# A change to a kernel

A Trainium2 kernel in raw Bass. Each change is traced through the code before it is run; then its result is given, and at the end why.

## The inputs

The reference program's inputs, by name, type and shape:

~~~text
L0_attn_x: float32 [32, 256, 128]
L0_attn_w_in: float32 [384, 128]
L0_attn_b_in: float32 [384]
L0_attn_w_out: float32 [128, 128]
L0_attn_b_out: float32 [128]
L0_ffn_router_w: float32 [64, 128]
L0_ffn_e_bias: float32 [64]
L0_ffn_Wg: float32 [64, 128, 64]
L0_ffn_Wu: float32 [64, 128, 64]
L0_ffn_Wd: float32 [64, 64, 128]
L0_ffn_SWg: float32 [128, 128]
L0_ffn_SWu: float32 [128, 128]
L0_ffn_SWd: float32 [128, 128]
L1_attn_Wq: float32 [4, 128, 128]
L1_attn_bq: float32 [4, 128]
L1_attn_Wk: float32 [4, 128, 128]
L1_attn_bk: float32 [4, 128]
L1_attn_Wv: float32 [4, 128, 128]
L1_attn_bv: float32 [4, 128]
L1_attn_Wo: float32 [4, 128, 128]
L1_attn_bo: float32 [4, 128]
L1_attn_u_bias: float32 [4, 16, 8]
L1_attn_W1: float32 [4, 512, 128]
L1_attn_b1: float32 [4, 512]
L1_attn_W2: float32 [4, 128, 512]
L1_attn_b2: float32 [4, 128]
L1_attn_ln1_w: float32 [4, 128]
L1_attn_ln1_b: float32 [4, 128]
L1_attn_ln2_w: float32 [4, 128]
L1_attn_ln2_b: float32 [4, 128]
L1_ffn_gate_w: float32 [8, 128]
L1_ffn_expert_w: float32 [8, 128, 128]
L1_ffn_expert_b: float32 [8, 128]
L1_ffn_combine_w: float32 [128, 128]
L2_attn_wq: float32 [128, 16, 8]
L2_attn_wk: float32 [128, 16, 8]
L2_attn_wv: float32 [128, 16, 8]
L2_attn_wo: float32 [128, 128]
L2_attn_omega: float32 [32, 8]
L2_attn_ln1_g: float32 [128]
L2_attn_ln1_b: float32 [128]
L2_attn_w1: float32 [128, 512]
L2_attn_b1: float32 [512]
L2_attn_w2: float32 [512, 128]
L2_attn_b2: float32 [128]
L2_attn_ln2_g: float32 [128]
L2_attn_ln2_b: float32 [128]
L2_ffn_w_gate: float32 [352, 128]
L2_ffn_w_up: float32 [352, 128]
L2_ffn_w_down: float32 [128, 352]
L3_attn_W: float32 [128, 384]
L3_attn_b: float32 [384]
L3_ffn_base_W: float32 [128, 128]
L3_ffn_base_b: float32 [128]
L3_ffn_disc_mu: float32 [8, 128]
L3_ffn_disc_sigma: float32 [8, 128]
L3_ffn_down_W: float32 [8, 128, 64]
L3_ffn_down_b: float32 [8, 64]
L3_ffn_up_W: float32 [8, 64, 128]
L3_ffn_up_b: float32 [8, 128]
L3_ffn_conv_W: float32 [8, 128, 128]
L3_ffn_conv_b: float32 [8, 128]
~~~

## The kernel

This version passes the check below. Parts that the changes do not touch are left out, as marked.

~~~python
import math
import concourse.bass as bass
from concourse import mybir
from contextlib import ExitStack
F32, BF16, I32 = mybir.dt.float32, mybir.dt.bfloat16, mybir.dt.int32
ALU = mybir.AluOpType
ACT = mybir.ActivationFunctionType
AX = mybir.AxisListType
P = 128
D = 128
SEQS, SEQ = 32, 256
TILES = SEQS * SEQ // P
QT = SEQ // P
BLK = 512
BT = BLK // P
BLOCKS = TILES // BT
HEADS, HD = 16, 8
# ... lines 18 to 21 left out
        self.eng = eng
    def link(self, ins):
        self.eng.drain()
def rows(buf, first, count):
    return buf[:, bass.ds(first, count), :]
def ln_stats(v, chain, src, stats, moments, done):
    nt = src.shape[1]
    for t in range(nt):
        ins = v.bn_stats(stats[:, t, :], src[:, t, :])
    chain.link(ins)
    for t in range(nt):
        ins = v.bn_aggr(moments[:, t, :], stats[:, t, :])
    ins.then_inc(done, 1)
def ln_rstd(g, chain, moments, veps, minus_half, rstd, eps, done, apart):
    nt = rstd.shape[1]
    g.sem_inc(apart, 1)
    chain.link(g.tensor_scalar_add(veps[:, 0:nt], moments[:, 0:nt, 1], eps))
    g.tensor_tensor(rstd[:, 0:nt], veps[:, 0:nt], minus_half[:, 0:nt], op=ALU.pow).then_inc(done, 1)
def ln_apply(v, src, moments, rstd, xn):
    for t in range(src.shape[1]):
        ins = v.tensor_scalar(xn[:, t, :], src[:, t, :], moments[:, t, 0:1], rstd[:, t:t + 1],
                              ALU.subtract, ALU.mult)
    return ins
# ... lines 45 to 47 left out
    def sb(self, name, shape, dt=F32):
        return self.stack.enter_context(self.nc.sbuf_tensor(self.tag + name, shape, dt))
    def ps(self, name, shape, dt=F32):
        return self.stack.enter_context(self.nc.psum_tensor(self.tag + name, shape, dt))
    def sem(self, names):
        made = [self.stack.enter_context(self.nc.semaphore(self.tag + n)) for n in names.split()]
        self.sems += made
        return made if len(made) > 1 else made[0]
# ... lines 56 to 59 left out
def rounds(eng, step, count, behind=False):
    step(-1, True, False, False)
    step(0, True, True, False)
    with eng.Fori(0, count - 2) as i:
        step(i + 1, True, True, behind)
    step(count - 1, False, True, behind)
    if behind:
        step(count, False, False, True)
def later(n, least):
    return not isinstance(n, int) or n >= least
# ... lines 70 to 72 left out
        stats = k.sb("stats", [P, BT, 6]); moments = k.sb("moments", [P, BT, 2])
        veps = k.sb("veps", [P, TILES]); mhalf = k.sb("mhalf", [P, TILES])
        setup, veps_done, rstd_done = k.sem("setup veps_done rstd_done")
# ... lines 76 to 81 left out
                g.tensor_tensor(core["rstd"][:, :], veps[:, :], mhalf[:, :], op=ALU.pow).then_inc(rstd_done, 1)
# ... lines 83 to 104 left out
    return v.tensor_tensor(dst, centred, wide("rstd"), op=ALU.mult)
QPART = [0, 1, 2, 0, 1, 0]
KPART = [0, 0, 0, 1, 1, 2]
def attention(nc, core, tag, store, eps, w, rel, layer=None):
# ... lines 109 to 111 left out
    W_IN = 16 * (14 if rel else 8)
    SCALE = float(HD) ** -0.5
    with ExitStack() as held:
        def sb(name, shape, dt=F32):
            return held.enter_context(nc.sbuf_tensor(tag + name, shape, dt))
        def ps(name, shape, dt=F32):
            return held.enter_context(nc.psum_tensor(tag + name, shape, dt))
        sems = []
        def sem(name):
            s = held.enter_context(nc.semaphore(tag + name))
            sems.append(s)
            return s
# ... lines 124 to 126 left out
        mhalf = sb("mhalf", [P, QT])
        maskq = sb("maskq", [P, P], BF16); maskk = sb("maskk", [P, P], BF16)
        esel = sb("esel", [P, HEADS, P], BF16)
        stats = sb("stats", [P, QT, 6]); moments = sb("moments", [P, QT, 2])
        veps = sb("veps", [P, QT]); rstd = sb("rstd", [P, QT])
        xn = sb("xn", [P, QT, D]); xnT = [sb(f"xnT{b}", [P, SEQ]) for b in range(2)]
# ... lines 133 to 144 left out
            lnw = sb("lnw", [P, 2]); u12 = sb("u12", [P, 2 * D])
# ... lines 146 to 157 left out
        AT = dict(T=ring[:, 0:SEQ], C0=bank[0], C1=bank[1], Q=pctx[:, 0:SEQ], K=ring[:, 0:SEQ],
# ... lines 159 to 185 left out
        with nc.Block() as block:
# ... lines 187 to 202 left out
                def step(n, b, half, qk, val, att, outp):
                    if not qk:
                        return
                    m = n + 2
                    sp.wait_ge(parts_done, m + 1)
                    if not isinstance(m, int) or m >= 2:
                        sp.wait_ge(pv_done, (m - 1) * GROUPS)
                    sp.dma_start(scratch[b].rearrange("c s p t -> p (c s) t"),
                                 parts[b][:, :, :, :].rearrange("p c s t -> p (c s) t")).then_inc(wrote[b], 16)
                    sp.wait_ge(wrote[b], (half + 2) * 16)
                    for c in range(6):
                        for comp, dst, part in ((0, sq[b], QPART[c]), (1, sk[b], KPART[c]),
                                                (2, sq[b], QPART[c]))[:NS]:
                            lo = c * HD + (48 if comp == 2 else 0)
                            sp.dma_start(dst[lo:lo + HD, :, :],
                                         scratch[b][comp, part].rearrange("(h r) t -> r h t", r=HD)
                                         ).then_inc(stack[b], 16)
# ... lines 220 to 384 left out
            def _(pe):
# ... lines 386 to 390 left out
                def step(n, b, half, qk, val, att, outp):
# ... lines 392 to 524 left out
                    if val:
                        pe.wait_ge(stack[vb], (half + 1 + b) * 16 * READS)
                        maxima(n + 1, vb, 0)
                    if att:
                        values(3)
                every_round(pe, step)
# ... lines 531 to 537 stand in the diff
        w1 = k.sb("w1", [P, CH * P]); w2 = k.sb("w2", [P, CH, D])
# ... lines 539 to 638 stand in the diff
        k = Held(nc, stack, tag)
        stats = k.sb("stats", [P, BT, 6]); moments = k.sb("moments", [P, BT, 2])
        veps = k.sb("veps", [P, BT]); rstd = k.sb("rstd", [P, BT]); mhalf = k.sb("mhalf", [P, BT])
        xn = k.sb("xn", [P, BT, D]); scaled = k.sb("scaled", [P, BT, D])
        gb = k.sb("gb", [P, 2, D])
        w_in, setup, apart, stats_done, rstd_done = k.sem("w_in setup apart stats_done rstd_done")
        with nc.Block() as block:
            if then == "add":
                @block.sync
                def _(sp):
                    sp.dma_start(gb[:, :, :], w.partition_broadcast(P)).then_inc(w_in, 16)
            @block.gpsimd
            def _(g):
                chain = Chain(g)
                g.memset(mhalf[:, :], -0.5).then_inc(setup, 1)
                g.wait_ge(setup, 1)
                with g.Fori(0, BLOCKS) as n:
                    g.wait_ge(stats_done, n + 1)
# ... lines 657 to 677 left out
def routed_experts(nc, core, tag, w):
    E, GR, EG, TOPK, KG = 64, 8, 8, 8, 4
    CH = E // 2
    OUT_AT, T_AT, LOGIT_AT, COEF_AT = 1, 4, 8, 29
    ROUTE_AT = 11
    with ExitStack() as stack:
# ... lines 684 to 687 left out
        stats = k.sb("stats", [P, BT, 6]); moments = k.sb("moments", [P, BT, 2])
        veps = k.sb("veps", [P, BT]); rstd = k.sb("rstd", [P, BT]); mhalf = k.sb("mhalf", [P, BT])
        xn = k.sb("xn", [P, BT, D]); nextT = k.sb("nextT", [P, BLK]); xnT = k.sb("xnT", [P, BLK])
# ... lines 691 to 695 left out
        rank = k.sb("rank", [P, BT * GR]); gmask = k.sb("gmask", [P, BT * GR])
        masked = k.sb("masked", [P, BT, E]); top = k.sb("top", [P, BT, 8]); left = k.sb("left", [P, BT, E])
        picked = k.sb("picked", [P, BT, E]); wsum = k.sb("wsum", [P, BT]); winv = k.sb("winv", [P, BT])
        coef = k.sb("coef", [P, BT, E]); crest = k.sb("crest", [P, BT, E])
# ... lines 700 to 702 left out
        silu = [k.sb(f"silu{b}", [P, BLK]) for b in range(2)]
        gated = k.sb("gated", [P, BLK]); hidden = [k.sb(f"hidden{b}", [P, BLK]) for b in range(2)]
        oT = k.sb("oT", [P, BLK])
        pG = [k.ps(f"pG{b}", [P, BLK]) for b in range(2)]; pU = [k.ps(f"pU{b}", [P, BLK]) for b in range(2)]
        pC = [k.ps(f"pC{b}", [P, BLK]) for b in range(2)]
        pO = k.ps("pO", [P, BLK]); misc = k.ps("misc", [P, BLK])
# ... lines 709 to 714 left out
        W_IN = 16 * 11
        with nc.Block() as block:
# ... lines 717 to 729 left out
                def step(n, ahead, now, back):
                    if ahead:
                        g.wait_ge(stats_done, n + 2)
                        ln_rstd(g, chain, moments, veps, mhalf, rstd, 1e-5, rstd_done, apart)
                rounds(g, step, BLOCKS, behind=True)
            @block.vector
            def _(v):
                chain = Chain(v)
                v.wait_ge(w_in, W_IN)
                def tt(out, a, b, op):
                    chain.link(v.tensor_tensor(out, a, b, op=op))
                def route(part, m):
# ... lines 742 to 754 left out
                    if part == 2:
# ... lines 756 to 758 left out
                        other = gs[:, :].rearrange("p (t o g) -> p t o g", o=1, g=GR).broadcast_to((P, BT, GR, GR))
# ... lines 760 to 883 left out
            def _(pe):
                pe.wait_ge(w_in, W_IN)
                ident, identb = core["ident"], core["identb"]
# ... lines 887 to 911 left out
                def step(n, ahead, now, back):
# ... lines 913 to 923 left out
                    for c in range(NC if now else 0):
# ... lines 925 to 927 left out
                        if ahead and c == T_AT:
                            if back:
                                pe.wait_ge(r_taken, n)
# ... lines 931 to 949 left out
                        make_T(m)
                        make_logits(m)
                        make_coef(m)
                    if back and not now:
                        make_out(n - 1)
                rounds(pe, step, BLOCKS, behind=True)
# ... lines 956 to 1177 stand in the diff
    HM = HEADS * M
    KS = float(HD) ** -0.25
    LOGM = -0.5 * math.log(M)
    row_moments(nc, core, tag + "m_", core["x"], 1e-5)
    with ExitStack() as stack:
        k = Held(nc, stack, tag)
# ... lines 1184 to 1192 left out
        pT = k.ps("pT", [P, BLK]); pF = [k.ps(f"pF{b}", [P, 2 * HM]) for b in range(2)]; pV = k.ps("pV", [P, BLK])
        pP = k.ps("pP", [P, BLK]); pK = k.ps("pK", [P, BLK])
        pN, pO = pK, pK
        (w_in, setup, wf_pe, wf_done, xn_done, t_pe, xnT_done, f_pe, sq_done,
         arg_done, ex_done, phi_done, v_done, pp_pe, phiT_done, kv_pe, kv_done, n_pe, ctx_done, c_pe, ctxT_done,
         o_pe) = k.sem(
# ... lines 1199 to 1201 left out
        W_IN = 16 * (4 + HEADS)
# ... lines 1203 to 1292 left out
                def step(n, ahead, now, back):
                    m = n + 1
                    if now:
                        act.wait_ge(pp_pe, n * QT + 1)
                        act.activation(phiT[:, 0, :], pP[:, :], ACT.Copy).then_inc(phiT_done, 1)
                    if ahead:
                        act.wait_ge(t_pe, m + 1)
                        act.activation(xnT[:, :], pT[:, 0:SEQ], ACT.Copy).then_inc(xnT_done, 1)
                    if now:
                        act.wait_ge(pp_pe, n * QT + 2)
                        act.activation(phiT[:, 1, :], pP[:, :], ACT.Copy).then_inc(phiT_done, 1)
                    if ahead:
                        lengths(m, 0)
                        exponentials(m, 0)
                        lengths(m, 1)
                    if now:
                        act.wait_ge(c_pe, n + 1)
                        act.activation(ctxT[:, :], pT[:, 0:SEQ], ACT.Copy).then_inc(ctxT_done, 1)
                    if ahead:
                        exponentials(m, 1)
# ... lines 1313 to 1385 left out
    I, B16 = 352, 16
# ... lines 1387 to 1395 left out
        xn = k.sb("xn", [P, BT, D]); xq = k.sb("xq", [P, BT, D]); xqT = k.sb("xqT", [P, BLK])
        amax = k.sb("amax", [P, WIDE // B16]); scl = k.sb("scl", [P, WIDE // B16]); inv = k.sb("inv", [P, WIDE // B16])
        mag = k.sb("mag", [P, WIDE]); low = k.sb("low", [P, WIDE]); high = k.sb("high", [P, WIDE])
        silu = [k.sb(f"silu{b}", [P, I]) for b in range(2)]
# ... lines 1400 to 1402 left out
        pT = k.ps("pT", [P, BLK])
        pG = [k.ps(f"pG{b}", [P, BLK]) for b in range(2)]; pU = [k.ps(f"pU{b}", [P, BLK]) for b in range(2)]
        pH = k.ps("pH", [P, BLK]); pO = k.ps("pO", [P, BLK])
# ... lines 1406 to 1429 left out
                def step(n, b, ahead, now, back):
                    if not ahead:
                        return
                    m, mb = n + 1, 1 - b
                    for t in range(BT):
                        g.wait_ge(silu_done, m * BT + t + 1)
                        if later(m, 2):
                            g.wait_ge(hq_done, m - 1)
                        g.sem_inc(apart, 1)
                        g.tensor_tensor(hid[mb][:, t, :], up[t % 2][:, :], silu[t % 2][:, :], op=ALU.mult
                                        ).then_inc(hid_done, 1)
# ... lines 1441 to 1564 left out
def one_head_attention(nc, core, tag, w):
    SCALE = float(D) ** -0.5
# ... lines 1567 to 1572 left out
        xn = k.sb("xn", [P, QT, D]); xnT = k.sb("xnT", [P, SEQ])
# ... lines 1574 to 1576 left out
        pT = k.ps("pT", [P, BLK]); pQ = k.ps("pQ", [P, BLK]); pK = k.ps("pK", [P, BLK]); pV = k.ps("pV", [P, BLK])
# ... lines 1578 to 1688 left out
def adapters(nc, core, tag, w):
    E, R = 8, 64
    W = R + D + D + 3
    row_moments(nc, core, tag + "m_", core["x"], 1e-5)
    with ExitStack() as stack:
# ... lines 1694 to 1699 left out
        xn = k.sb("xn", [P, QT, D]); xnT = k.sb("xnT", [P, SEQ]); sqr = k.sb("sqr", [P, SEQ])
        sum1 = k.sb("sum1", [P, 1]); sum2 = k.sb("sum2", [P, 1]); mean1 = k.sb("mean1", [P, 1])
        mean2 = k.sb("mean2", [P, 1])
        gain = k.sb("gain", [1, E]); best = k.sb("best", [1, E]); at = k.sb("at", [1, E], mybir.dt.uint32)
# ... lines 1704 to 1706 left out
        pT = k.ps("pT", [P, BLK]); pL = k.ps("pL", [P, BLK]); pB = k.ps("pB", [P, BLK]); pH = k.ps("pH", [P, BLK])
# ... lines 1708 to 1712 left out
        W_IN = 16 * 11
        DOWN, UP, CONV, BD, BU, BC = 0, R, R + D, R + 2 * D, R + 2 * D + 1, R + 2 * D + 2
        with nc.Block() as block:
# ... lines 1716 to 1798 left out
            def _(pe):
                ident = core["ident"]
                pe.wait_ge(w_in, W_IN)
                pe.wait_ge(disc_done, 1)
                def step(n, ahead, now, back):
# ... lines 1804 to 1809 left out
                    if ahead:
# ... lines 1811 to 1813 left out
                        ins.then_inc(t_pe, 1)
# ... lines 1815 to 1818 left out
                    if ahead:
# ... lines 1820 to 1822 left out
                        pe.matmul(pL[0:1, 0:E], onescol[:, :], square[:, :], start=False, stop=True).then_inc(l_pe, 1)
# ... lines 1824 to 1830 left out
                    if now:
                        pe.wait_ge(yT_done, n + 1)
                        if later(n, 1):
                            pe.wait_ge(x_done, n)
                        for t in range(QT):
                            ins = pe.transpose(pR[:, t * P:(t + 1) * P], yT[:, t * P:(t + 1) * P], ident)
# ... lines 1837 to 1853 stand in the diff
    return {n[len(prefix):]: x for n, x in a.items() if n.startswith(prefix)}
def stage_a0(nc, core, a):
    attention(nc, core, "a0_", core["x"], 1e-5, part_of(a, "a0_"), False)
def stage_f0(nc, core, a):
    routed_experts(nc, core, "f0_", part_of(a, "f0_"))
def stage_a1(nc, core, a):
    normalise(nc, core, "i1_", core["x"], 1e-5, "init")
    with nc.Fori(0, 4) as layer:
        attention(nc, core, "a1_", core["h"], 1e-6, part_of(a, "a1_"), True, layer)
        feed_forward(nc, core, "f1_", core["h"], 1e-6, part_of(a, "f1_"), True, layer)
def stage_r1(nc, core, a):
# ... lines 1865 to 1872 stand in the diff
    one_head_attention(nc, core, "a3_", part_of(a, "a3_"))
def stage_f3(nc, core, a):
    adapters(nc, core, "f3_", part_of(a, "f3_"))
def load_core(nc, a, pool):
    core = {}
    x = pool("x_store", [P, TILES, D])
    h = pool("h_store", [P, TILES, D])
    ident = pool("ident", [P, P])
    identb = pool("identb", [P, P], BF16)
    core["mean"], core["rstd"] = pool("row_mean", [P, TILES]), pool("row_rstd", [P, TILES])
    got = nc.alloc_semaphore("core_in")
    with nc.Block() as block:
        @block.sync
        def _(sp):
            sp.dma_start(ident[:, :], a["ident"]).then_inc(got, 16)
            sp.dma_start(identb[:, :], a["identb"]).then_inc(got, 16)
            for c in range(8):
                sp.dma_start(x[:, c * 8:(c + 1) * 8, :],
                             a["x"].rearrange("s (t p) d -> p (s t) d", p=P)[:, c * 8:(c + 1) * 8, :]
                             ).then_inc(got, 16)
            sp.wait_ge(got, 160)
    core.update(x=x, h=h, ident=ident[:, :], identb=identb[:, :])
    for name in ("maskq", "maskk", "esel", "turn", "kturn", "tri", "selhm", "sell", "diag", "iota8"):
        core[name] = a[name]
# ... lines 1897 to 1994 left out
    core = load_core(nc, a, lambda name, shape, dt=F32: nc.alloc_sbuf_tensor(name, shape, dt))
# ... lines 1996 to 2020 left out
~~~

## The check

Each version is built for the chip and then run in the instruction-level simulator with its race detector on. The run must end, and the outputs must be finite and agree with the reference within bounds. A version can fail by a data race, a semaphore race, a deadlock, NaN or inf, wrong values, a read of memory that it has not written, or a refusal by the build. The simulator fills memory that was never written with NaN and refuses most reads of bytes that still belong to an earlier tile.

## Change 1, to the kernel above

~~~diff
--- before.py
+++ after.py
@@ -531,7 +531,7 @@
         for s in sems:
             nc.gpsimd.sem_clear(s)
         nc.all_engine_barrier()
-def feed_forward(nc, core, tag, store, eps, w, add_to_store, layer=None):
+def feed_forward(nc, core, tag, store, eps, w, add_to_store, layer=None, gb=None):
     CH = 4
     with ExitStack() as stack:
         k = Held(nc, stack, tag)
@@ -539,100 +539,140 @@
         lnw = k.sb("lnw", [P, 2]); b1 = k.sb("b1", [P, CH]); b2 = k.sb("b2", [P, 1])
         stats = k.sb("stats", [P, BT, 6]); moments = k.sb("moments", [P, BT, 2])
         veps = k.sb("veps", [P, BT]); rstd = k.sb("rstd", [P, BT]); mhalf = k.sb("mhalf", [P, BT])
-        xn = k.sb("xn", [P, BT, D]); xnT = k.sb("xnT", [P, BLK])
+        xn = k.sb("xn", [P, BT, D]); xnT = [k.sb(f"xnT{b}", [P, BLK]) for b in range(2)]
         act_out = k.sb("act_out", [P, CH, BLK]); oT = k.sb("oT", [P, BLK])
+        if gb is not None:
+            gain = k.sb("gain", [P, 2, D]); out = k.sb("out", [P, BT, D]); scaled = k.sb("scaled", [P, BT, D])
+            stats2 = k.sb("stats2", [P, BT, 6]); moments2 = k.sb("moments2", [P, BT, 2])
+            veps2 = k.sb("veps2", [P, BT]); rstd2 = k.sb("rstd2", [P, BT])
         pT = k.ps("pT", [P, BLK]); pH = [k.ps(f"pH{c}", [P, BLK]) for c in range(CH)]
-        pO = k.ps("pO", [P, BLK]); pR = k.ps("pR", [P, BLK])
+        pO = [k.ps(f"pO{b}", [P, BLK]) for b in range(2)]; pR = k.ps("pR", [P, BLK])
         (w_in, setup, apart, stats_done, rstd_done, xn_done, t_pe, xnT_done, h_pe, gelu_done, o_pe, o_done,
-         r_pe, r_taken) = k.sem("w_in setup apart stats_done rstd_done xn_done t_pe xnT_done h_pe gelu_done "
-                                "o_pe o_done r_pe r_taken")
-        W_IN = 16 * 5
+         r_pe, r_taken, stats2_done, rstd2_done, affine_done, x_done) = k.sem(
+            "w_in setup apart stats_done rstd_done xn_done t_pe xnT_done h_pe gelu_done "
+            "o_pe o_done r_pe r_taken stats2_done rstd2_done affine_done x_done")
+        W_IN = 16 * (5 if gb is None else 6)
         with nc.Block() as block:
             @block.sync
             def _(sp):
-                for dst, name in ((w1[:, :], "w1"), (w2[:, :, :], "w2"), (lnw[:, :], "ln"), (b1[:, :], "b1"),
+                for dst, name in ((lnw[:, :], "ln"), (w1[:, :], "w1"), (b1[:, :], "b1"), (w2[:, :, :], "w2"),
                                   (b2[:, :], "b2")):
                     sp.dma_start(dst, w[name] if layer is None else w[name][layer]).then_inc(w_in, 16)
+                if gb is not None:
+                    sp.dma_start(gain[:, :, :], gb.partition_broadcast(P)).then_inc(w_in, 16)
             @block.gpsimd
             def _(g):
                 chain = Chain(g)
                 g.memset(mhalf[:, :], -0.5).then_inc(setup, 1)
                 g.wait_ge(setup, 1)
-                def step(n, ahead, now, back):
-                    if ahead:
-                        g.wait_ge(stats_done, n + 2)
+                g.wait_ge(w_in, W_IN)
+                def step(n, b):
+                    if gb is not None and within(n - 1):
+                        g.wait_ge(stats2_done, n)
+                        ln_rstd(g, chain, moments2, veps2, mhalf, rstd2, eps, rstd2_done, apart)
+                    if within(n + 3):
+                        g.wait_ge(stats_done, n + 4)
                         ln_rstd(g, chain, moments, veps, mhalf, rstd, eps, rstd_done, apart)
-                rounds(g, step, BLOCKS)
+                    if gb is not None and within(n - 1):
+                        g.wait_ge(r_taken, n)
+                        if later(n, 2):
+                            g.wait_ge(x_done, n - 1)
+                        chain.link(g.tensor_tensor(scaled[:, :, :], out[:, :, :],
+                                                   gain[:, 0:1, :].broadcast_to((P, BT, D)), op=ALU.mult))
+                        g.tensor_tensor(scaled[:, :, :], scaled[:, :, :],
+                                        gain[:, 1:2, :].broadcast_to((P, BT, D)), op=ALU.add).then_inc(affine_done, 1)
+                deep(g, step)
             @block.vector
             def _(v):
                 chain = Chain(v)
-                def step(n, ahead, now, back):
-                    if ahead:
-                        m = n + 1
-                        src = rows(store, m * BT, BT)
-                        v.drain()
-                        ln_stats(v, chain, src, stats, moments, stats_done)
-                        v.wait_ge(rstd_done, m + 1)
-                        if later(m, 1):
-                            v.wait_ge(xnT_done, m)
-                        ln_apply(v, src, moments, rstd, xn).then_inc(xn_done, 1)
-                    if now:
-                        v.wait_ge(r_pe, n + 1)
-                        dst = rows(store, n * BT, BT)
+                def step(n, b):
+                    if within(n + 2):
+                        v.wait_ge(rstd_done, n + 3)
+                        if later(n, -1):
+                            v.wait_ge(t_pe, n + 2)
+                        ln_apply(v, rows(store, (n + 2) * BT, BT), moments, rstd, xn).then_inc(xn_done, 1)
+                    if within(n - 1):
+                        v.wait_ge(r_pe, n)
                         got = pR[:, :].rearrange("p (t d) -> p t d", d=D)
-                        if add_to_store:
-                            v.tensor_tensor(dst, got, dst, op=ALU.add).then_inc(r_taken, 1)
+                        if gb is not None:
+                            ln_stats(v, chain, got, stats2, moments2, stats2_done)
                         else:
-                            v.tensor_copy(dst, got).then_inc(r_taken, 1)
-                rounds(v, step, BLOCKS)
+                            dst = rows(store, (n - 1) * BT, BT)
+                            if add_to_store:
+                                v.tensor_tensor(dst, got, dst, op=ALU.add).then_inc(r_taken, 1)
+                            else:
+                                v.tensor_copy(dst, got).then_inc(r_taken, 1)
+                    v.drain()
+                    if within(n + 3):
+                        ln_stats(v, chain, rows(store, (n + 3) * BT, BT), stats, moments, stats_done)
+                    if gb is not None and within(n - 2):
+                        v.wait_ge(affine_done, n - 1)
+                        dst = rows(core["x"], (n - 2) * BT, BT)
+                        v.tensor_tensor(dst, scaled[:, :, :], dst, op=ALU.add).then_inc(x_done, 1)
+                    if gb is not None and within(n - 1):
+                        v.wait_ge(rstd2_done, n)
+                        if later(n, 2):
+                            v.wait_ge(affine_done, n - 1)
+                        ln_apply(v, got, moments2, rstd2, out).then_inc(r_taken, 1)
+                deep(v, step)
             @block.scalar
             def _(act):
                 act.wait_ge(w_in, W_IN)
-                def step(n, ahead, now, back):
-                    if now:
-                        for c in range(CH):
-                            act.wait_ge(h_pe, n * CH + c + 1)
+                def step(n, b):
+                    for c in range(CH):
+                        if c == CH - 1:
+                            if within(n + 2):
+                                act.wait_ge(t_pe, n + 3)
+                                act.activation(xnT[b][:, :], pT[:, :], ACT.Identity, bias=lnw[:, 1:2], scale=lnw[:, 0:1]
+                                               ).then_inc(xnT_done, 1)
+                            if within(n):
+                                act.wait_ge(o_pe, n + 1)
+                                if later(n, 1):
+                                    act.wait_ge(r_pe, n)
+                                act.activation(oT[:, :], pO[b][:, :], ACT.Identity, bias=b2[:, 0:1]).then_inc(o_done, 1)
+                        if within(n + 1):
+                            act.wait_ge(h_pe, (n + 1) * CH + c + 1)
                             act.activation(act_out[:, c, :], pH[c][:, :], ACT.Gelu, bias=b1[:, c:c + 1]
                                            ).then_inc(gelu_done, 1)
-                    if ahead:
-                        act.wait_ge(t_pe, n + 2)
-                        act.activation(xnT[:, :], pT[:, :], ACT.Identity, bias=lnw[:, 1:2], scale=lnw[:, 0:1]
-                                       ).then_inc(xnT_done, 1)
-                    if now:
-                        act.wait_ge(o_pe, n + 1)
-                        if later(n, 1):
-                            act.wait_ge(r_pe, n)
-                        act.activation(oT[:, :], pO[:, :], ACT.Identity, bias=b2[:, 0:1]).then_inc(o_done, 1)
-                rounds(act, step, BLOCKS)
+                deep(act, step)
             @block.tensor
             def _(pe):
                 pe.wait_ge(w_in, W_IN)
-                def step(n, ahead, now, back):
-                    if now:
-                        pe.wait_ge(xnT_done, n + 1)
-                        for c in range(CH):
-                            pe.matmul(pH[c][:, :], w1[:, c * P:(c + 1) * P], xnT[:, :], start=True, stop=True
+                ident = core["ident"]
+                def step(n, b):
+                    if not add_to_store and within(n):
+                        if later(n, 2):
+                            pe.wait_ge(o_done, n - 1)
+                        pe.matmul(pO[b][:, :], ident, xnT[b][:, :], start=True, stop=False)
+                    for c in range(CH):
+                        if within(n):
+                            pe.wait_ge(gelu_done, n * CH + c + 1)
+                            if c == 0 and add_to_store and later(n, 2):
+                                pe.wait_ge(o_done, n - 1)
+                            ins = pe.matmul(pO[b][:, :], w2[:, c, :], act_out[:, c, :],
+                                            start=(c == 0 and add_to_store), stop=(c == CH - 1))
+                            if c == CH - 1:
+                                ins.then_inc(o_pe, 1)
+                        if within(n + 1):
+                            if c == 0:
+                                pe.wait_ge(xnT_done, n + 2)
+                            pe.matmul(pH[c][:, :], w1[:, c * P:(c + 1) * P], xnT[1 - b][:, :], start=True, stop=True
                                       ).then_inc(h_pe, 1)
-                        if not add_to_store:
-                            pe.matmul(pO[:, :], core["ident"], xnT[:, :], start=True, stop=False)
-                    if ahead:
-                        pe.wait_ge(xn_done, n + 2)
-                        for t in range(BT):
-                            ins = pe.transpose(pT[:, t * P:(t + 1) * P], xn[:, t, :], core["ident"])
-                        ins.then_inc(t_pe, 1)
-                    if now:
-                        for c in range(CH):
-                            pe.wait_ge(gelu_done, n * CH + c + 1)
-                            ins = pe.matmul(pO[:, :], w2[:, c, :], act_out[:, c, :],
-                                            start=(c == 0 and add_to_store), stop=(c == CH - 1))
-                        ins.then_inc(o_pe, 1)
-                        pe.wait_ge(o_done, n + 1)
-                        if later(n, 1):
-                            pe.wait_ge(r_taken, n)
-                        for t in range(BT):
-                            ins = pe.transpose(pR[:, t * P:(t + 1) * P], oT[:, t * P:(t + 1) * P], core["ident"])
-                        ins.then_inc(r_pe, 1)
-                rounds(pe, step, BLOCKS)
+                        if c == 1 and within(n - 1):
+                            pe.wait_ge(o_done, n)
+                            if later(n, 2):
+                                pe.wait_ge(r_taken, n - 1)
+                            for t in range(BT):
+                                ins = pe.transpose(pR[:, t * P:(t + 1) * P], oT[:, t * P:(t + 1) * P], ident)
+                            ins.then_inc(r_pe, 1)
+                        if c == 2 and within(n + 2):
+                            pe.wait_ge(xn_done, n + 3)
+                            if later(n, -1):
+                                pe.wait_ge(xnT_done, n + 2)
+                            for t in range(BT):
+                                ins = pe.transpose(pT[:, t * P:(t + 1) * P], xn[:, t, :], ident)
+                            ins.then_inc(t_pe, 1)
+                deep(pe, step)
         k.clear()
 def normalise(nc, core, tag, src_store, eps, then, w=None):
     with ExitStack() as stack:
@@ -956,222 +996,170 @@
         k.clear()
 def top2_experts(nc, core, tag, w):
     E = 8
-    EV = 5
     with ExitStack() as stack:
         k = Held(nc, stack, tag)
         we = k.sb("we", [P, E * D]); wgate = k.sb("wgate", [P, E]); wc = k.sb("wc", [P, D])
-        tri = k.sb("tri", [P, E * E])
-        be = k.sb("be", [3, E * D]); bpart = k.sb("bpart", [3, 3, E * D], BF16); brest = k.sb("brest", [3, E * D])
-        bpick = k.sb("bpick", [3, E * D]); b3 = k.sb("b3", [3, E * D], BF16); ones3 = k.sb("ones3", [3, P], BF16)
+        be = k.sb("be", [P, E * D]); tri = k.sb("tri", [P, E * E])
         stats = k.sb("stats", [P, BT, 6]); moments = k.sb("moments", [P, BT, 2])
         veps = k.sb("veps", [P, BT]); rstd = k.sb("rstd", [P, BT]); mhalf = k.sb("mhalf", [P, BT])
-        xn = k.sb("xn", [P, BT, D]); xnT = [k.sb(f"xnT{b}", [P, BLK]) for b in range(2)]
+        xn = k.sb("xn", [P, BT, D]); xnT = k.sb("xnT", [P, BLK])
         lg = k.sb("lg", [P, BT, E]); mx = k.sb("mx", [P, BT]); ex = k.sb("ex", [P, BT, E])
         sm = k.sb("sm", [P, BT]); inv = k.sb("inv", [P, BT]); pr = k.sb("pr", [P, BT, E])
         more = k.sb("more", [P, BT * E, E]); same = k.sb("same", [P, BT * E, E]); rank = k.sb("rank", [P, BT, E])
-        coef = [k.sb(f"coef{b}", [P, BT, E]) for b in range(2)]
+        coef = k.sb("coef", [P, BT, E])
+        pre = [k.sb(f"pre{b}", [P, E * D]) for b in range(2)]
         silu = [k.sb(f"silu{b}", [P, E, D]) for b in range(2)]
-        part = [k.sb(f"part{b}", [P, E - EV, D]) for b in range(2)]
+        part = [k.sb(f"part{b}", [P, E, D]) for b in range(2)]
         mixed = [k.sb(f"mixed{b}", [P, D]) for b in range(2)]; mixT = k.sb("mixT", [P, D])
-        acc = [k.sb(f"acc{b}", [P, D]) for b in range(2)]
         pT = k.ps("pT", [P, BLK]); pL = k.ps("pL", [P, BLK])
         pE = [k.ps(f"pE{b}", [P, E * D]) for b in range(2)]
         pM = k.ps("pM", [P, BLK]); pO = k.ps("pO", [P, BLK])
-        (w_in, setup, apart, bias_done, stats_done, rstd_done, xn_done, t_pe, xnT_done, logit_pe, max_done, exp_done,
-         coef_done, e_pe, silu_done, part_done, mixed_done, m_pe, mixT_done, o_pe, x_done
-         ) = k.sem("w_in setup apart bias_done stats_done rstd_done xn_done t_pe xnT_done logit_pe max_done exp_done "
-                   "coef_done e_pe silu_done part_done mixed_done m_pe mixT_done o_pe x_done")
+        (w_in, setup, apart, stats_done, rstd_done, xn_done, t_pe, xnT_done, logit_pe, max_done, exp_done,
+         coef_done, e_pe, pre_done, silu_done, part_done, mixed_done, m_pe, mixT_done, o_pe, x_done
+         ) = k.sem("w_in setup apart stats_done rstd_done xn_done t_pe xnT_done logit_pe max_done exp_done "
+                   "coef_done e_pe pre_done silu_done part_done mixed_done m_pe mixT_done o_pe x_done")
         W_IN = 16 * 5
         with nc.Block() as block:
             @block.sync
             def _(sp):
-                for dst, src in ((be, w["be"].partition_broadcast(3)), (wgate, w["gate"]),
-                                 (tri, core["tri"].partition_broadcast(P)), (we, w["we"]), (wc, w["wc"])):
+                for dst, src in ((we, w["we"]), (wgate, w["gate"]), (wc, w["wc"]),
+                                 (be, w["be"].partition_broadcast(P)), (tri, core["tri"].partition_broadcast(P))):
                     sp.dma_start(dst[:, :], src).then_inc(w_in, 16)
             @block.gpsimd
             def _(g):
                 chain = Chain(g)
                 g.memset(mhalf[:, :], -0.5).then_inc(setup, 1)
-                g.memset(ones3[:, :], 1.0).then_inc(setup, 1)
-                g.wait_ge(setup, 2)
-                def step(n, b):
-                    if within(n + 2):
-                        g.wait_ge(stats_done, n + 3)
+                g.wait_ge(setup, 1)
+                def step(n, ahead, now, back):
+                    if ahead:
+                        g.wait_ge(stats_done, n + 2)
                         ln_rstd(g, chain, moments, veps, mhalf, rstd, 1e-5, rstd_done, apart)
-                    if within(n):
-                        g.wait_ge(coef_done, n + 1)
+                    if now:
                         for t in range(BT):
+                            g.wait_ge(coef_done, n + 1)
                             g.wait_ge(silu_done, n * BT + t + 1)
-                            if t >= 2 or later(n, 1):
-                                g.wait_ge(m_pe, n * BT + t - 1)
-                            g.tensor_tensor(part[t % 2][:, :, :], silu[t % 2][:, EV:E, :],
-                                            coef[b][:, t, EV:E].unsqueeze(2).broadcast_to((P, E - EV, D)), op=ALU.mult
+                            g.sem_inc(apart, 1)
+                            if t >= 2:
+                                g.wait_ge(mixed_done, n * BT + t - 1)
+                            g.tensor_tensor(part[t % 2][:, :, :], silu[t % 2][:, :, :],
+                                            coef[:, t, :].unsqueeze(2).broadcast_to((P, E, D)), op=ALU.mult
                                             ).then_inc(part_done, 1)
-                piped(g, step)
+                rounds(g, step, BLOCKS)
             @block.vector
             def _(v):
                 chain = Chain(v)
                 v.wait_ge(w_in, W_IN)
                 def tt(out, a, b, op):
                     chain.link(v.tensor_tensor(out, a, b, op=op))
-                chain.link(v.tensor_copy(bpart[:, 0, :], be[:, :]))
-                tt(brest[:, :], be[:, :], bpart[:, 0, :], ALU.subtract)
-                chain.link(v.tensor_copy(bpart[:, 1, :], brest[:, :]))
-                tt(bpart[:, 2, :], brest[:, :], bpart[:, 1, :], ALU.subtract)
-                chain.link(v.tensor_scalar(bpick[:, :], bpart[:, 0, :], core["ident"][0:3, 0:1], None, ALU.mult))
-                chain.link(v.scalar_tensor_tensor(out=brest[:, :], in0=bpart[:, 1, :], scalar=core["ident"][0:3, 1:2],
-                                                  in1=bpick[:, :], op0=ALU.mult, op1=ALU.add))
-                v.scalar_tensor_tensor(out=b3[:, :], in0=bpart[:, 2, :], scalar=core["ident"][0:3, 2:3],
-                                       in1=brest[:, :], op0=ALU.mult, op1=ALU.add).then_inc(bias_done, 1)
-                def statistics(m):
-                    src = rows(core["x"], m * BT, BT)
-                    tt(src, src, rows(core["h"], m * BT, BT), ALU.add)
-                    ln_stats(v, chain, src, stats, moments, stats_done)
-                def shifted(m):
-                    v.wait_ge(logit_pe, m + 1)
+                def route(n):
+                    v.wait_ge(logit_pe, n + 1)
                     logits = pL[:, 0:BT * E].rearrange("p (t e) -> p t e", e=E)
                     chain.link(v.tensor_reduce(mx[:, :], logits, op=ALU.max, axis=AX.X))
                     v.tensor_tensor(lg[:, :, :], logits, mx[:, :].unsqueeze(2).broadcast_to((P, BT, E)),
                                     op=ALU.subtract).then_inc(max_done, 1)
-                def chosen(m, b):
-                    v.wait_ge(exp_done, m + 1)
+                    v.wait_ge(exp_done, n + 1)
                     chain.link(v.tensor_reduce(sm[:, :], ex[:, :, :], op=ALU.add, axis=AX.X))
                     chain.link(v.reciprocal(inv[:, :], sm[:, :]))
                     tt(pr[:, :, :], ex[:, :, :], inv[:, :].unsqueeze(2).broadcast_to((P, BT, E)), ALU.mult)
                     other = pr[:, :, :].unsqueeze(2).broadcast_to((P, BT, E, E))
                     own = pr[:, :, :].unsqueeze(3).broadcast_to((P, BT, E, E))
-                    v.tensor_tensor(more[:, :, :].rearrange("p (t g) h -> p t g h", g=E), other, own, op=ALU.is_gt)
+                    tt(more[:, :, :].rearrange("p (t g) h -> p t g h", g=E), other, own, ALU.is_gt)
                     tt(same[:, :, :].rearrange("p (t g) h -> p t g h", g=E), other, own, ALU.is_equal)
                     flat = same[:, :, :].rearrange("p (t g) h -> p t (g h)", g=E)
                     tt(flat, flat, tri[:, :].unsqueeze(1).broadcast_to((P, BT, E * E)), ALU.mult)
                     tt(more[:, :, :], more[:, :, :], same[:, :, :], ALU.add)
                     chain.link(v.tensor_reduce(rank[:, :, :].rearrange("p t e -> p (t e)"), more[:, :, :],
                                                op=ALU.add, axis=AX.X))
-                    v.scalar_tensor_tensor(out=coef[b][:, :, :], in0=rank[:, :, :], scalar=2.0, in1=pr[:, :, :],
-                                           op0=ALU.is_lt, op1=ALU.mult).then_inc(coef_done, 1)
+                    chain.link(v.tensor_scalar(rank[:, :, :], rank[:, :, :], 2.0, None, ALU.is_lt))
+                    v.tensor_tensor(coef[:, :, :], rank[:, :, :], pr[:, :, :], op=ALU.mult).then_inc(coef_done, 1)
+                def mix(n):
+                    for t in range(BT + 1):
+                        if t < BT:
+                            v.wait_ge(e_pe, n * BT + t + 1)
+                            v.tensor_tensor(pre[t % 2][:, :], pE[t % 2][:, :], be[:, :], op=ALU.add
+                                            ).then_inc(pre_done, 1)
+                        if t >= 1:
+                            v.wait_ge(part_done, n * BT + t)
+                            if t >= 3:
+                                v.wait_ge(m_pe, n * BT + t - 2)
+                            v.tensor_reduce(mixed[(t - 1) % 2][:, :],
+                                            part[(t - 1) % 2][:, :, :].rearrange("p e d -> p d e"),
+                                            op=ALU.add, axis=AX.X).then_inc(mixed_done, 1)
+                def step(n, ahead, now, back):
+                    m = n + 1
                     v.drain()
-                def mix(n, b, t):
-                    v.wait_ge(silu_done, n * BT + t + 1)
-                    s, c = silu[t % 2], coef[b]
-                    chain.link(v.tensor_scalar(acc[0][:, :], s[:, 0, :], c[:, t, 0:1], None, ALU.mult))
-                    for e in range(1, EV - 1):
-                        chain.link(v.scalar_tensor_tensor(out=acc[e % 2][:, :], in0=s[:, e, :], scalar=c[:, t, e:e + 1],
-                                                          in1=acc[1 - e % 2][:, :], op0=ALU.mult, op1=ALU.add))
-                    if t >= 2 or later(n, 1):
-                        v.wait_ge(m_pe, n * BT + t - 1)
-                    v.scalar_tensor_tensor(out=mixed[t % 2][:, :], in0=s[:, EV - 1, :], scalar=c[:, t, EV - 1:EV],
-                                           in1=acc[EV % 2][:, :], op0=ALU.mult, op1=ALU.add).then_inc(mixed_done, 1)
-                def add_out(o):
-                    dst = rows(core["x"], o * BT, BT)
-                    v.wait_ge(o_pe, (o + 1) * BT)
-                    v.tensor_tensor(dst, pO[:, :].rearrange("p (t d) -> p t d", d=D), dst, op=ALU.add
-                                    ).then_inc(x_done, 1)
-                def step(n, b):
-                    v.drain()
-                    if within(n + 2):
-                        statistics(n + 2)
-                    if within(n + 1):
-                        shifted(n + 1)
-                    if within(n):
-                        mix(n, b, 0)
-                    if within(n + 2):
-                        v.wait_ge(rstd_done, n + 3)
-                        if later(n, -1):
-                            v.wait_ge(t_pe, n + 2)
-                        ln_apply(v, rows(core["x"], (n + 2) * BT, BT), moments, rstd, xn).then_inc(xn_done, 1)
-                    if within(n):
-                        mix(n, b, 1)
-                    if within(n + 1):
-                        v.drain()
-                        chosen(n + 1, 1 - b)
-                    if within(n):
-                        mix(n, b, 2)
-                    if later(n, 1):
-                        add_out(n - 1)
-                    if within(n):
-                        mix(n, b, 3)
-                piped(v, step)
+                    if now:
+                        route(n)
+                    if ahead:
+                        src = rows(core["x"], m * BT, BT)
+                        tt(src, src, rows(core["h"], m * BT, BT), ALU.add)
+                        ln_stats(v, chain, src, stats, moments, stats_done)
+                        v.wait_ge(rstd_done, m + 1)
+                        if now:
+                            v.wait_ge(t_pe, n + 1)
+                        ln_apply(v, src, moments, rstd, xn).then_inc(xn_done, 1)
+                    if now:
+                        mix(n)
+                        dst = rows(core["x"], n * BT, BT)
+                        v.wait_ge(o_pe, n * BT + BT)
+                        tt(dst, pO[:, :].rearrange("p (t d) -> p t d", d=D), dst, ALU.add)
+                        v.sem_inc(x_done, 1)
+                rounds(v, step, BLOCKS)
             @block.scalar
             def _(act):
                 act.wait_ge(w_in, W_IN)
-                def take_mixed(q):
-                    act.wait_ge(m_pe, q + 1)
-                    act.activation(mixT[:, :], pM[:, 0:D], ACT.Copy).then_inc(mixT_done, 1)
-                def step(n, b):
-                    for t in range(BT):
-                        if t >= 2 and within(n):
-                            take_mixed(n * BT + t - 2)
-                        if t < 2 and later(n, 1):
-                            take_mixed(n * BT + t - 2)
-                        if within(n):
-                            act.wait_ge(e_pe, n * BT + t + 1)
-                            if t >= 2 or later(n, 1):
-                                act.wait_ge(part_done, n * BT + t - 1)
-                                act.wait_ge(mixed_done, n * BT + t - 1)
-                            act.activation(silu[t % 2][:, :, :].rearrange("p e d -> p (e d)"), pE[t % 2][:, :],
+                def step(n, ahead, now, back):
+                    m = n + 1
+                    if now:
+                        act.wait_ge(max_done, n + 1)
+                        act.activation(ex[:, :, :], lg[:, :, :], ACT.Exp).then_inc(exp_done, 1)
+                    for t in range(BT + 2):
+                        if now and t < BT:
+                            act.wait_ge(pre_done, n * BT + t + 1)
+                            act.activation(silu[t % 2][:, :, :].rearrange("p e d -> p (e d)"), pre[t % 2][:, :],
                                            ACT.Silu).then_inc(silu_done, 1)
-                        if t == 0 and within(n + 1):
-                            act.wait_ge(max_done, n + 2)
-                            act.activation(ex[:, :, :], lg[:, :, :], ACT.Exp).then_inc(exp_done, 1)
-                    if within(n + 2):
-                        act.wait_ge(t_pe, n + 3)
-                        act.activation(xnT[b][:, :], pT[:, :], ACT.Copy).then_inc(xnT_done, 1)
-                piped(act, step)
+                        if now and t >= 2:
+                            act.wait_ge(m_pe, n * BT + t - 1)
+                            act.activation(mixT[:, :], pM[:, 0:D], ACT.Copy).then_inc(mixT_done, 1)
+                        if ahead and t == BT - 1:
+                            act.wait_ge(t_pe, m + 1)
+                            act.activation(xnT[:, :], pT[:, :], ACT.Copy).then_inc(xnT_done, 1)
+                rounds(act, step, BLOCKS)
             @block.tensor
             def _(pe):
                 pe.wait_ge(w_in, W_IN)
-                pe.wait_ge(setup, 2)
-                pe.wait_ge(bias_done, 1)
-                ident = core["ident"]
-                def experts(n, b, t):
-                    if t >= 2 or later(n, 1):
-                        pe.wait_ge(silu_done, n * BT + t - 1)
-                    for half in range(2):
-                        out, cols = pE[t % 2][:, half * BLK:(half + 1) * BLK], slice(half * BLK, (half + 1) * BLK)
-                        pe.matmul(out, ones3[:, :], b3[:, cols], start=True, stop=False)
-                        ins = pe.matmul(out, xnT[b][:, t * P:(t + 1) * P], we[:, cols], start=False, stop=True)
-                    ins.then_inc(e_pe, 1)
-                def turn_mixed(q, t):
-                    pe.wait_ge(mixed_done, q + 1)
-                    pe.wait_ge(part_done, q + 1)
-                    if later(q, 1):
-                        pe.wait_ge(mixT_done, q)
-                    pe.matmul(pM[:, 0:D], mixed[t % 2][:, :], ident, start=True, stop=False)
-                    for e in range(E - EV):
-                        ins = pe.matmul(pM[:, 0:D], part[t % 2][:, e, :], ident, start=False, stop=(e == E - EV - 1))
-                    ins.then_inc(m_pe, 1)
-                def combine(o, q, t):
-                    pe.wait_ge(mixT_done, q + 1)
-                    if t % BT == 0 and later(o, 1):
-                        pe.wait_ge(x_done, o)
-                    pe.matmul(pO[:, (t % BT) * D:(t % BT + 1) * D], mixT[:, :], wc[:, :], start=True, stop=True
-                              ).then_inc(o_pe, 1)
-                def step(n, b):
-                    if within(n + 1):
-                        pe.wait_ge(xnT_done, n + 2)
-                        if later(n, 0):
-                            pe.wait_ge(max_done, n + 1)
+                def step(n, ahead, now, back):
+                    m = n + 1
+                    if now:
+                        pe.wait_ge(xnT_done, n + 1)
                         for t in range(BT):
-                            ins = pe.matmul(pL[:, t * E:(t + 1) * E], xnT[1 - b][:, t * P:(t + 1) * P], wgate[:, :],
+                            ins = pe.matmul(pL[:, t * E:(t + 1) * E], xnT[:, t * P:(t + 1) * P], wgate[:, :],
                                             start=True, stop=True)
                         ins.then_inc(logit_pe, 1)
-                    for t in range(BT):
-                        back = within(n) if t >= 2 else later(n, 1)
-                        o = n if t >= 2 else n - 1
-                        if back:
-                            turn_mixed(n * BT + t - 2, t)
-                        if within(n):
-                            experts(n, b, t)
-                        if back:
-                            combine(o, n * BT + t - 2, t - 2)
-                        if t == 2 and within(n + 2):
-                            pe.wait_ge(xn_done, n + 3)
-                            if later(n, -1):
-                                pe.wait_ge(xnT_done, n + 2)
+                    for t in range(BT + 2):
+                        if now and t < BT:
+                            if t >= 2:
+                                pe.wait_ge(pre_done, n * BT + t - 1)
+                            elif later(n, 1):
+                                pe.wait_ge(pre_done, n * BT)
+                            for half in range(2):
+                                ins = pe.matmul(pE[t % 2][:, half * BLK:(half + 1) * BLK], xnT[:, t * P:(t + 1) * P],
+                                                we[:, half * BLK:(half + 1) * BLK], start=True, stop=True)
+                            ins.then_inc(e_pe, 1)
+                        if now and t >= 2:
+                            pe.wait_ge(mixed_done, n * BT + t - 1)
+                            if later(n, 1):
+                                pe.wait_ge(x_done, n)
+                            pe.transpose(pM[:, 0:D], mixed[t % 2][:, :], core["ident"]).then_inc(m_pe, 1)
+                            pe.wait_ge(mixT_done, n * BT + t - 1)
+                            pe.matmul(pO[:, (t - 2) * D:(t - 1) * D], mixT[:, :], wc[:, :], start=True, stop=True
+                                      ).then_inc(o_pe, 1)
+                        if ahead and t == BT - 1:
+                            pe.wait_ge(xn_done, m + 1)
                             for u in range(BT):
-                                ins = pe.transpose(pT[:, u * P:(u + 1) * P], xn[:, u, :], ident)
+                                ins = pe.transpose(pT[:, u * P:(u + 1) * P], xn[:, u, :], core["ident"])
                             ins.then_inc(t_pe, 1)
-                piped(pe, step)
+                rounds(pe, step, BLOCKS)
         k.clear()
 def performer(nc, core, tag, w):
     M = 32
@@ -1837,17 +1825,14 @@
                         ins.then_inc(r_pe, 1)
                 rounds(pe, step, SEQS)
         k.clear()
-def piped(eng, step):
-    step(-2, 0)
-    step(-1, 1)
-    step(0, 0)
-    with eng.Fori(0, (BLOCKS - 4) // 2) as i:
-        step(i * 2 + 1, 1)
-        step(i * 2 + 2, 0)
-    step(BLOCKS - 3, 1)
-    step(BLOCKS - 2, 0)
-    step(BLOCKS - 1, 1)
-    step(BLOCKS, 0)
+def deep(eng, step):
+    for n in range(-3, 3):
+        step(n, n % 2)
+    with eng.Fori(0, (BLOCKS - 6) // 2) as i:
+        step(i * 2 + 3, 1)
+        step(i * 2 + 4, 0)
+    for n in range(BLOCKS - 3, BLOCKS + 2):
+        step(n, n % 2)
 def within(n, first=0):
     return not isinstance(n, int) or first <= n < BLOCKS
 def part_of(a, prefix):
@@ -1865,8 +1850,7 @@
     top2_experts(nc, core, "r1_", part_of(a, "r1_"))
 def stage_l2(nc, core, a):
     performer(nc, core, "p2_", part_of(a, "p2_"))
-    feed_forward(nc, core, "g2_", core["h"], 1e-6, part_of(a, "g2_"), False)
-    normalise(nc, core, "n2_", core["h"], 1e-6, "add", a["n2_gb"])
+    feed_forward(nc, core, "g2_", core["h"], 1e-6, part_of(a, "g2_"), False, None, a["n2_gb"])
 def stage_q2(nc, core, a):
     fp4_feed_forward(nc, core, "q2_", part_of(a, "q2_"))
 def stage_a3(nc, core, a):
~~~

### Trace

1. Hunks in order.
 - `feed_forward` gains `gb`, `xnT` x2 and `pO` x2. It also gains optional `gain`, `out`, `scaled`, `stats2`, `moments2`, `veps2`, `rstd2`, four semaphores and a deeper pipeline through `deep`.
 - `top2_experts` loses the bias split and `piped`. It gains `be` on 128 partitions, `pre` x2 and `pre_done`, and single `xnT` and `coef`, under `rounds`.
 - `piped` becomes `deep`.
 - `stage_l2` drops `normalise` and passes `a["n2_gb"]`.

2. `deep`, with BLOCKS = 64/4 = 16: static n = -3..2, five Fori trips n = 3..12, then static 13..17. In the loop b is 1 for odd n and 0 for even, which equals n % 2; -3 % 2 = 1 agrees. Inside the loop every `within` is true: n+3 <= 15 and n-2 >= 1. The last `rows` start is 15*4 = 60, ending at 64. Block 15 is added to x at n = 17, the last step.

3. PSUM. `feed_forward`: pT 1 + pH 4 + pO 2 + pR 1 = 8 banks. `top2_experts`: pE 2*2 + pT, pL, pM, pO = 8. Both fill PSUM exactly. The left side of the unpacking has 18 names, and so has the string. SBUF growth in `feed_forward` is under 8 KiB.

4. `xnT` parity: Act writes block n+2 to `xnT[b]` in step n. Could block n still be in use there? PE reads it for pH in step n-1 and for the identity matmul at the top of step n. Act waits `t_pe, n + 3`, incremented at c == 2 of PE step n, after both. The Trainium skill's TensorE page says matmuls complete in program order, so that count covers the reads.

5. `pT`: PE waits `xnT_done, n + 2` before block n+2; n = -2 is the first use and needs no wait. `xn`: DVE waits `t_pe, n + 2`, meaning block n+1 has been transposed, before overwriting. At n = -1 that is 1.

6. `act_out` and `pH`: for each c, PE issues the pO matmul reading `act_out[c]` of block n, then pH[c] of block n+1 with `h_pe`. Act's gelu waits `(n + 1) * CH + c + 1`, so the read is over. PE writes pH[c] after `gelu_done, n * CH + c + 1`. At n = -1 block 0 has no earlier user.

7. `pO[b]`: block n replaces n-2, and PE waits `o_done, n - 1`, which counts blocks 0..n-2. Without add_to_store the wait precedes the identity matmul, which has `start=True`; with it, the wait stands at c == 0, where `start` is true. Other groups opened meanwhile lie in other banks, so their zero regions do not meet. `oT`: Act waits `r_pe, n`; PE reads after `o_done, n`.

8. Does the order deadlock? Middle step n = 5:
 - PE c0 needs gelu 21 and xnT_done 7, both from Act step 4.
 - PE c1 needs o_done 5 (Act step 4) and r_taken 4 (DVE step 4).
 - PE c2 needs xn_done 8, from the top of DVE step 5, which needs rstd_done 8 (Pool step 4) and t_pe 7 (PE step 4).
 - Act at c == 3 needs t_pe 8, o_pe 6 and r_pe 5. PE reaches o_pe 6 with gelu 24, from the end of Act step 4.
 
 No backward edge appears. Start: DVE step -3 makes stats 0; step -2 makes xn 0; PE step -2 transposes it; Act step -2 makes xnT 0; PE step -1 makes pH.

9. The fused normalisation in step n:
 - DVE waits `r_pe, n`, makes `stats2`/`moments2` from pR, adds block n-2 to x, waits `rstd2_done, n`, then writes `out` and increments `r_taken`.
 - Pool waits `stats2_done, n`, makes rstd2, then rstd, then waits `r_taken, n` and `x_done, n - 1`.
 
 Pool's `stats_done, n + 4` comes in DVE step n before DVE waits for rstd2, and rstd2 is issued earlier still. At n = 1 neither later-wait applies. At n = 2 DVE waits affine_done 1 (Pool step 1), adds block 0 and gives x_done 1, which Pool step 2 needs before overwriting `scaled`. At n = 17 DVE waits affine_done 16, from Pool step 16. It closes.

10. Reuse inside that chain.
 - `out` is overwritten after `affine_done, n - 1`, whose instruction follows a drained multiply that read it.
 - `moments2` is rewritten by `bn_aggr` only after the `chain.link` drain, so the previous `ln_apply` has finished reading it and rstd2. Pool's read is covered by rstd2_done of the previous step.
 - `moments` and `stats` are rewritten after `v.drain()`.
 - `veps`: stats_done n+4 follows DVE's wait for rstd_done n+3, so the earlier pow has finished. `veps2` likewise.
 - pR is rewritten only after `r_taken, n - 1`, and that count comes from the final read.

11. Operands. `bn_stats` and `tensor_scalar` read one PSUM tensor, permitted for VectorE; Pool touches only SBUF. `gain` is loaded before Pool's `w_in` wait of 96 (80 without gb). Both epsilons were 1e-6. Could a later stage need the h that is no longer written? `fp4_feed_forward` and `one_head_attention` receive `core`, and their reading lines are left out; `adapters` shows x.

12. With gb None, DVE adds pR to rows n-1 while statistics use rows n+3, which are disjoint. `r_taken` comes from that add. The layer loop is separated by the clear and the barrier.

13. `top2_experts` under `rounds`.
 - `pre[t%2]`: before pre t, DVE has waited for part t-2, which needed silu t-2, so `pre` has been read. That same chain guards `silu` through `pre_done`.
 - `pE`: `pre_done, n * BT + t - 1`, or `n * BT` for t < 2.
 - `part`: t >= 2 waits mixed_done; t < 2 waits coef_done n+1, issued after DVE drains past mix(n-1).
 - `coef`: route(n+1) follows part_done 4n+4.
 - `mixed`: m_pe n*BT+t-2 at t >= 3; for earlier t, the previous `o_pe` wait.

14. The single `xnT`: Act writes m after t_pe m+1, issued at t == 3 after the fourth expert matmuls. `pL`: the next logits need xnT, hence xn, which DVE makes after route(n). `pO`: PE waits `x_done, n`, incremented after a drained add. `pM` and `mixT` alternate through m_pe and mixT_done.

15. Deadlock there, t = 3: PE experts 3 needs pre_done 4n+2; DVE pre 3 needs e_pe 4n+4; Act silu 3 needs pre 3, then m_pe 4n+2, then t_pe. PE's transpose t = 3 needs mixed_done 4n+2, already within DVE's reach. xn_done m+1 is issued before mix(n). All advance. Each removed bias operand (`b3`, `ones3`) loses its reader as well, and `be` is added in fp32 after `w_in`.

16. Weighing: no printed line leaves a fault. The riskiest new access is DVE's repeated read of pR with PE's rewrite, closed by `pe.wait_ge(r_taken, n - 1)`; next is `scaled`, closed by `g.wait_ge(x_done, n - 1)`. Residual doubt lies in unseen users of `piped` or h. The forecast is a pass.

Verdict before the run: it passes the check (chance of passing: 86 in 100).

### Result

The version passed the check. It also gave the right result on a Trainium2 chip.

## Why change 1 passed

A near version failed with a data race:

~~~text
RaceCondition: Single-core race (core 0)
READ(g2_out) without proper synchronization with prior op WRITE(g2_out) which is DVE instruction #8189, but this READ is only synchronized with DVE instructions through #8188.
Prior Instruction I-9939 : DVE TensorScalarPtr wait:S[g2_rstd2_done]>=1 out=[dt.float32@g2_out_set:[[512, 128], [1, 128]]] in=[dt.float32@g2_pR_set:[[512, 128], [1, 128]], dt.float32@g2_moments2_set:[[8, 128], [1, 1]], dt.float32@g2_rstd2_set:[[4, 128], [1, 1]]] op0=AluOpType.subtract reverse0=False op1=AluOpType.mult reverse1=False apply_transpose=False is_tensor_scalar_addr=False is_scalar_tensor_tensor=False is_tensor_tensor_scan=False negate_second_output=False 
[cut]
~~~

From that version to this one:

~~~diff
--- before.py
+++ after.py
@@ -549,7 +549,7 @@
         pO = [k.ps(f"pO{b}", [P, BLK]) for b in range(2)]; pR = k.ps("pR", [P, BLK])
         (w_in, setup, apart, stats_done, rstd_done, xn_done, t_pe, xnT_done, h_pe, gelu_done, o_pe, o_done,
-         r_pe, r_taken, stats2_done, rstd2_done, out_done, affine_done, x_done) = k.sem(
+         r_pe, r_taken, stats2_done, rstd2_done, affine_done, x_done) = k.sem(
             "w_in setup apart stats_done rstd_done xn_done t_pe xnT_done h_pe gelu_done "
-            "o_pe o_done r_pe r_taken stats2_done rstd2_done out_done affine_done x_done")
+            "o_pe o_done r_pe r_taken stats2_done rstd2_done affine_done x_done")
         W_IN = 16 * (5 if gb is None else 6)
         with nc.Block() as block:
@@ -575,5 +575,5 @@
                         ln_rstd(g, chain, moments, veps, mhalf, rstd, eps, rstd_done, apart)
                     if gb is not None and within(n - 1):
-                        g.wait_ge(out_done, n)
+                        g.wait_ge(r_taken, n)
                         if later(n, 2):
                             g.wait_ge(x_done, n - 1)
@@ -615,10 +615,5 @@
                             v.wait_ge(affine_done, n - 1)
                         ln_apply(v, got, moments2, rstd2, out).then_inc(r_taken, 1)
-                        v.sem_inc(out_done, 1)
                 deep(v, step)
-                if gb is not None:
-                    v.wait_ge(affine_done, BLOCKS)
-                    dst = rows(core["x"], (BLOCKS - 1) * BT, BT)
-                    v.tensor_tensor(dst, scaled[:, :, :], dst, op=ALU.add)
             @block.scalar
             def _(act):
~~~

The easiest place to break is the handover of `out` from VectorE to Pool. `ln_apply(v, got, moments2, rstd2, out).then_inc(r_taken, 1)` puts the increment on the last of its four `tensor_scalar` writes. Pool's `g.wait_ge(r_taken, n)` precedes the multiply that reads `out`.

The near version kept that `r_taken` increment, but Pool waited on `out_done`, raised by a separate `v.sem_inc(out_done, 1)` with no drain before it. Its message says a READ of `g2_out` was ordered only through VectorE #8188, while the write was #8189. The printed write waits for `rstd2_done` >= 1, so it belongs to block 0. It is likely the first of the four, and the reader is likely Pool's multiply; neither is named.

The deciding rule is in the Trainium skill's PSUM page: an increment on a producing engine instruction fires at its completion, whereas a sequencer instruction waits only for earlier dispatch. That page also calls VectorE's queue strict FIFO, and the pass shows that the checker accepts the last write's increment for all four.

`x_done` in `top2_experts` may use `v.sem_inc` because `tt` drains first.

The near version's extra tail add would also have added block 15 a second time, since `deep` reaches n = 17; not run as a separate fault.

The trace in hindsight. Steps 9 and 10 decided it: Pool waits `r_taken, n`, and that count comes from `ln_apply`'s last instruction. Step 10 used this for `pR`, and step 9 only mentioned `out`; neither asked whether the increment sat on the write itself, and step 16 ranked `pR` and `scaled` above `out`. Step 2's count, block 15 added at n = 17, agrees with dropping the tail add. Step 11 left open whether a later stage needs the unwritten `h`, its reading lines being left out, and step 16 left unseen users of `piped` open; the pass settles both for this check.

To carry over. When a fused stage hands a VectorE result to Pool, check that the awaited increment sits on the last producing instruction or a later VectorE compute instruction, or follows a drain or a wait that covers it, rather than on a bare `sem_inc` after it.
